# Windowed attention, gated feed-forward and routed expert layer with residual

A Trainium2 kernel in raw Bass, and a series of changes to it. Each change is traced through the code, then its result is given.

The kernel normalises 8192 tokens in 16 chunks of 512, turns each chunk, computes router logits from it and stores it to `xnT_dram`. It then runs 16 pairs of batches: the tensor engine computes windowed attention scores from bfloat16 parts in `stack_q` and `stack_k`, the attention values, the gated feed-forward and the output projection, while the scalar and vector engines evacuate PSUM, the Pool engine splits the q and k results in SBUF and the sync engine feeds the buffers. Short results share two PSUM banks whose uses alternate; `shared_out` counts the results written and `shared_used` counts the releases. After the pairs, 80 sorted tiles pass through the routed experts, are scattered to `back_dram`, and are added to `x_res`. Each engine runs its own stream, with explicit semaphore waits ordering one against another; `pass_wait` adds one to `waits_passed` between instructions.

## The inputs

The reference program's inputs, by name, type and shape:

~~~text
L0_attn_x: float32 [32, 256, 128]
L0_attn_Wq: float32 [128, 128]
L0_attn_bq: float32 [128]
L0_attn_Wk: float32 [128, 128]
L0_attn_bk: float32 [128]
L0_attn_Wv: float32 [128, 128]
L0_attn_bv: float32 [128]
L0_attn_Wo: float32 [128, 128]
L0_attn_bo: float32 [128]
L0_ffn_w_router: float32 [16, 128]
L0_ffn_gate_up_proj: float32 [16, 128, 512]
L0_ffn_down_proj: float32 [16, 256, 128]
L0_ffn_w_gate: float32 [256, 128]
L0_ffn_w_up: float32 [256, 128]
L0_ffn_w_down: float32 [128, 256]
~~~

## The kernel

This version passes the check below. Parts that the changes do not touch are left out, as marked.

~~~python
from contextlib import ExitStack
import concourse.bass as bass
import numpy as np
from concourse import mybir
F32, BF16 = mybir.dt.float32, mybir.dt.bfloat16
I32, U32 = mybir.dt.int32, mybir.dt.uint32
ALU = mybir.AluOpType
ACT = mybir.ActivationFunctionType
AX = mybir.AxisListType
P = 128
BATCHES, SEQ, D = 32, 256, 128
HEADS, DH, WINDOW = 16, 8, 32
EXPERTS, F = 16, 256
TOKENS = BATCHES * SEQ
TILES = TOKENS // P
PAIR = 2 * SEQ
PAIRS = TOKENS // PAIR
PT = PAIR // P
SORTED = TILES + EXPERTS
EPS = 1e-5
FAR = -float(2.0**100)
ROW = D + 4
PART_ROWS = [0, 8, 16, 64, 72, 80]
Q_PARTS = [0, 0, 1, 1, 0, 2]
K_PARTS = [0, 1, 0, 1, 2, 0]
FINE_ROWS = list(range(24, 64)) + list(range(88, 112))
BLOCK_ROWS = list(range(112, 120))
MAX_ROW = 120
ROWS_Q, ROWS_K = 120, 123
Q_ITEM = [(0, 0, 128), (128, 96, 160)]
K_ITEM = [(0, 0, 160), (128, 128, 128)]
ITEMS = 16
POST = {1: ("turn", 0), 3: ("turn", 1), 6: ("back", 0), 7: ("back", 1), 9: ("sum", 0), 10: ("sum", 1)}
EVEN = {11: ("gate", 0), 12: ("up", 0), 13: ("gate", 1), 14: ("up", 1)}
ODD = {11: ("q", 0), 12: ("k", 0), 13: ("v", 0), 14: ("v", 1)}
# ... lines 36 to 54 left out
SHARED = shared_bank_order()
SHARED_PER_PAIR = 22
class Step:
    def __init__(self, ahead=None):
        self.ahead = ahead
    def value(self, at_ref, per_pair):
        return at_ref if self.ahead is None else at_ref + self.ahead * per_pair
    def wait(self, eng, sem, at_ref, per_pair):
        if self.ahead is not None or at_ref > 0:
            eng.wait_ge(sem, self.value(at_ref, per_pair))
class Count:
    def __init__(self, eng, sem):
        self.eng, self.sem, self.n, self.extra = eng, sem, 0, None
    def link(self, ins):
        ins.then_inc(self.sem, 1)
        self.n += 1
        self.eng.wait_ge(self.sem, self.n if self.extra is None else self.extra + self.n)
    def enter(self, turn, per_turn):
        self.extra, self.start, self.per_turn = turn * per_turn, self.n, per_turn
    def leave(self, turns):
        assert self.n - self.start == self.per_turn, (self.n - self.start, self.per_turn)
        self.n, self.extra = self.start + turns * self.per_turn, None
def build(nc, x, wq, bq, wk, bk, wv, bv, wo, bo, wr, wgu, wdn, wg, wu, wd, cst, mask_q, mask_k, tok, out):
    ctx = ExitStack()
    with ctx:
        def sb(name, shape, dt=F32):
            return ctx.enter_context(nc.sbuf_tensor(name, shape, dt))
        def sem(name):
            return ctx.enter_context(nc.semaphore(name))
        xnT_dram = nc.dram_tensor("xnT_keep", [PAIRS, P, PAIR], F32).ap()
        sorted_dram = nc.dram_tensor("sorted_keep", [SORTED * P, ROW], F32).ap()
        back_dram = nc.dram_tensor("back_keep", [TOKENS, D], F32).ap()
# ... lines 87 to 131 left out
        def scratch(at, *shape):
            n = int(np.prod(shape))
            ap = gu_sb[:, at:at + n]
            return ap if len(shape) == 1 else ap.rearrange("p (a b) -> p a b", b=shape[1])
        E, T = EXPERTS, TILES
# ... lines 137 to 152 left out
        bank = [ctx.enter_context(nc.psum_tensor(f"bank{b}", [P, 512], F32)) for b in range(8)]
# ... lines 154 to 161 left out
        xnT_stored = [sem(f"xnT_stored{b}") for b in range(2)]
        logits_out, logits_done = sem("logits_out"), sem("logits_done")
        top_done, exp_top_done, counted, ranked, routed = (
            sem(n) for n in ("top_done", "exp_top_done", "counted", "ranked", "routed"))
        dve_own, pool_own = sem("dve_own"), sem("pool_own")
        send_made = sem("send_made")
        sent = [sem(f"sent{b}") for b in range(2)]
        experts_loaded = sem("experts_loaded")
        xnT_loaded = [sem(f"xnT_loaded{b}") for b in range(2)]
        parts_made = sem("parts_made")
        stack_loaded = [sem(f"stack_loaded{b}") for b in range(2)]
        first_out, max_taken = sem("first_out"), sem("max_taken")
        second_out, exp_done, att_added, att_taken = (
            sem(n) for n in ("second_out", "exp_done", "att_added", "att_taken"))
        shared_out = [sem(f"shared_out{b}") for b in range(2)]
        shared_used = [sem(f"shared_used{b}") for b in range(2)]
        max_split, max_loaded = sem("max_split"), sem("max_loaded")
        recip_done, tanh_done, bo_added = sem("recip_done"), sem("tanh_done"), sem("bo_added")
        row_loaded = [sem(f"row_loaded{r}") for r in range(8)]
        row_turned, rowT_done, gu_out, e_tanh_done, e_gated_done, h_done = (
            sem(n) for n in ("row_turned", "rowT_done", "gu_out", "e_tanh_done", "e_gated_done", "h_done"))
        h_turned, e_hT_done, y_out, y_done = (sem(n) for n in ("h_turned", "e_hT_done", "y_out", "y_done"))
        y_sent = [sem(f"y_sent{r}") for r in range(4)]
        back_loaded = [sem(f"back_loaded{r}") for r in range(4)]
        all_added, out_stored = sem("all_added"), sem("out_stored")
        block = ctx.enter_context(nc.Block())
        x_by_chunk = x.rearrange("(c k p) d -> c p k d", p=P, k=PT)
        out_by_chunk = out.rearrange("(c k p) d -> c p k d", p=P, k=PT)
        back_by_chunk = back_dram.rearrange("(c k p) d -> c p k d", p=P, k=PT)
        def shared(what, of, part, step):
            at = SHARED[(what, of, part)]
            return at % 2, step.value(at // 2, SHARED_PER_PAIR // 2)
        def shared_wait_free(eng, what, of, part, step):
            b, _ = shared(what, of, part, step)
            step.wait(eng, shared_used[b], SHARED[(what, of, part)] // 2, SHARED_PER_PAIR // 2)
            return b
        def shared_wait_out(eng, what, of, part, step):
            b, _ = shared(what, of, part, step)
            step.wait(eng, shared_out[b], SHARED[(what, of, part)] // 2 + 1, SHARED_PER_PAIR // 2)
            return b
        def shared_wait_used(eng, what, of, part, step):
            b, _ = shared(what, of, part, step)
            step.wait(eng, shared_used[b], SHARED[(what, of, part)] // 2 + 1, SHARED_PER_PAIR // 2)
        def over_pairs(eng, emit, count=None, per_turn=0):
            for i in (0, 1):
                emit(i, Step())
            with eng.Fori(0, 6) as turn:
                if count:
                    count.enter(turn, per_turn)
                for i in (2, 3):
                    emit(i, Step(turn * 2))
            if count:
                count.leave(6)
            for i in (14, 15):
                emit(i, Step())
        def over_sorted(eng, emit):
            for s in range(8):
                emit(s, None)
            with eng.Fori(0, SORTED // 8 - 2) as turn:
                for s in range(8, 16):
                    emit(s, turn * 8)
            for s in range(SORTED - 8, SORTED):
                emit(s, None)
        def pass_wait(eng):
            eng.sem_inc(waits_passed, 1)
        def plus(value, ahead, factor=1):
            return value if ahead is None else value + (ahead if factor == 1 else ahead * factor)
        def wait_count(eng, s, value, ahead):
            if ahead is not None or value > 0:
                eng.wait_ge(s, plus(value, ahead))
        @block.sync
        def _(sp):
            def load_x(c, half, b, to):
                if to is None or to > 0:
                    sp.wait_ge(x_loaded[b], half)
                    pass_wait(sp)
                sp.dma_start(x_res[:, bass.ds(c * PT, PT), :] if to is None else x_res[:, c * PT:c * PT + PT, :],
                             x_by_chunk[bass.ds(c, 1), :, :, :].rearrange("a p k d -> (a p) k d") if to is None else x_by_chunk[c]).then_inc(x_loaded[b], 16)
            for c in (0, 1):
                load_x(c, 0, c, 0)
            with sp.Fori(1, PAIRS // 2) as k:
                for b in range(2):
                    load_x(k * 2 + b, k * 16, b, None)
            sp.wait_ge(masks_loaded, 32)
            for b in range(2):
                for stack, mask in ((stack_q, mask_q_sb), (stack_k, mask_k_sb)):
                    sp.dma_start(stack[b][:, :, :].rearrange("p h (u n) -> p (h u) n", u=2),
                                 mask[:, :].unsqueeze(1).to_broadcast([P, 2 * HEADS, SEQ])).then_inc(stacks_masked, 16)
            def load_xnT(i, step):
                if i >= 2:
                    shared_wait_out(sp, "up", i - 2, 1, step)
                    pass_wait(sp)
                src = xnT_dram[i] if step.ahead is None else xnT_dram[bass.ds(step.ahead + i, 1), :, :].rearrange("a p n -> (a p) n")
                sp.dma_start(xnT[i % 2][:, :], src).then_inc(xnT_loaded[i % 2], 16)
            def stack_parts(i, step):
                step.wait(sp, parts_made, 2 * i + 2, 2)
                pass_wait(sp)
                step.wait(sp, second_out, 2 * ITEMS * (i - 1), 2 * ITEMS)
                pass_wait(sp)
                for stack, parts, which in ((stack_q, q_parts, Q_PARTS), (stack_k, k_parts, K_PARTS)):
                    for row, part in zip(PART_ROWS, which):
                        sp.dma_start(stack[i % 2][row:row + DH, :, :], parts[:, part, :]).then_inc(stack_loaded[i % 2], 16)
            def stack_max(n, step):
                shared_wait_used(sp, "max", n, 0, step)
                half = (n % 2) * SEQ
                for part in range(3):
                    sp.dma_start(stack_q[(n // 2) % 2][MAX_ROW + part:MAX_ROW + part + 1, :, half:half + SEQ],
                                 maxT[HEADS * part:HEADS * part + HEADS, :]).then_inc(max_loaded, 16)
            for b in range(2):
                sp.wait_ge(xnT_stored[b], 16 * (PAIRS // 2))
            sp.wait_ge(stacks_masked, 64)
            sp.wait_ge(logits_out, PAIRS)
            plain = Step()
            load_xnT(0, plain)
            load_xnT(1, plain)
            stack_parts(0, plain)
            stack_parts(1, plain)
            sp.wait_ge(routed, 1)
            sp.dma_start(gu_sb[:, :].rearrange("p (e f) -> p e f", e=EXPERTS), wgu.rearrange("e p f -> p e f")).then_inc(experts_loaded, 16)
            sp.dma_start(dn_sb[:, :].rearrange("p (e u d) -> p e u d", e=EXPERTS, u=2), wdn.rearrange("e (u p) d -> p e u d", p=P)).then_inc(experts_loaded, 16)
            stack_max(0, plain)
            def pair(i, step):
                if 1 <= i < PAIRS - 1:
                    stack_parts(i + 1, step)
                if i + 2 < PAIRS:
                    load_xnT(i + 2, step)
                stack_max(2 * i + 1, step)
                if i + 1 < PAIRS:
                    stack_max(2 * i + 2, step)
            over_pairs(sp, pair)
            sp.wait_ge(att_added, ITEMS * BATCHES)
            for b in range(2):
                sp.wait_ge(sent[b], 16 * TILES // 2)
            by_tile = sorted_dram.rearrange("(s p) c -> s p c", p=P)
            def load_row(s, ahead):
                if ahead is not None or s >= 8:
                    sp.wait_ge(y_sent[s % 4], plus((s - 8) // 4 * 16 + 16, ahead, 4))
                    pass_wait(sp)
                src = by_tile[s] if ahead is None else by_tile[bass.ds(ahead + s, 1), :, :].rearrange("a p c -> (a p) c")
                sp.dma_start(ring[:, s % 8, :], src).then_inc(row_loaded[s % 8], 16)
            over_sorted(sp, load_row)
            for r in range(4):
                sp.wait_ge(y_sent[r], 16 * SORTED // 4)
            def load_back(c, ahead):
                if ahead is not None:
                    sp.wait_ge(all_added, plus(c - 3, ahead))
                    pass_wait(sp)
                src = back_by_chunk[c] if ahead is None else back_by_chunk[bass.ds(ahead + c, 1), :, :, :].rearrange("a p k d -> (a p) k d")
                sp.dma_start(fetched[:, c % 4, :, :], src).then_inc(back_loaded[c % 4], 16)
            for c in range(4):
                load_back(c, None)
            with sp.Fori(0, PAIRS // 4 - 1) as turn:
                for c in range(4, 8):
                    load_back(c, turn * 4)
            sp.wait_ge(out_stored, 16 * PAIRS)
        @block.gpsimd
        def _(pool):
            own = Count(pool, pool_own)
            blank = send[:, 0:2, :, :].rearrange("p a b c -> p (a b) c")
            nc.gpsimd.memset(blank[:, :, 0:D], 0.0)
            nc.gpsimd.memset(blank[:, :, D:ROW].bitcast(I32), TOKENS).then_inc(blank_made, 1)
            own.link(nc.gpsimd.memset(neg_half[:, :], -0.5))
            for c in range(PAIRS):
# ... lines 325 to 332 left out
            def split(i):
                for k, (full, parts) in enumerate(((q32, q_parts), (k32, k_parts))):
                    shared_wait_used(pool, "qk"[k], i, 0, plain)
                    own.link(nc.gpsimd.tensor_tensor(full[:, :], full[:, :], parts[:, 0, :], ALU.subtract))
                    own.link(nc.gpsimd.tensor_scalar(parts[:, 1, :], full[:, :], 1.0, 0.0, ALU.mult, ALU.add))
                    nc.gpsimd.tensor_tensor(parts[:, 2, :], full[:, :], parts[:, 1, :], ALU.subtract).then_inc(parts_made, 1)
# ... lines 339 to 359 left out
            def add_bo(i):
                for n in (2 * i, 2 * i + 1):
                    for qt in range(2):
                        shared_wait_used(pool, "sum", n, qt, plain)
                t = slice(i * PT, i * PT + PT)
                nc.gpsimd.tensor_tensor(x_res[:, t, :], x_res[:, t, :], bo_sb[:, :].unsqueeze(1).to_broadcast([P, PT, D]),
                                        ALU.add).then_inc(bo_added, 1)
# ... lines 367 to 374 left out
            add_bo(PAIRS - 1)
            def send_back(s, ahead):
                pool.wait_ge(y_done, plus(s + 1, ahead))
                pass_wait(pool)
                nc.gpsimd.indirect_dma_start(
                    back_dram, bass.IndirectOffsetOnAxis(ring[:, s % 8, D:D + 1].bitcast(U32), 0),
                    e_y[:, s % 4, :], None, bounds_check=TOKENS - 1, oob_is_err=False).then_inc(y_sent[s % 4], 16)
            over_sorted(pool, send_back)
        @block.scalar
        def _(act):
            act.dma_start(cst_sb[:, :], cst).then_inc(const_loaded, 16)
            act.dma_start(wr_sb[:, :], wr).then_inc(const_loaded, 16)
            act.dma_start(mask_q_sb[:, :], mask_q).then_inc(masks_loaded, 16)
            act.dma_start(mask_k_sb[:, :], mask_k).then_inc(masks_loaded, 16)
            loads = [(wq_sb[:, :], wq), (wk_sb[:, :], wk), (wv_sb[:, :], wv), (wo_sb[:, :], wo), (wg_sb[:, :], wg),
                     (wu_sb[:, :], wu), (wd_sb[:, :].rearrange("p (u d) -> p u d", u=2), wd.rearrange("(u p) d -> p u d", p=P)),
                     (bq_sb[:, :], bq), (bk_sb[:, :], bk), (bv_sb[:, :], bv.to_broadcast([P, D])),
                     (bo_sb[:, :], bo.to_broadcast([P, D])), (tok_sb[:, :], tok)]
            for dst, src in loads:
                act.dma_start(dst, src).then_inc(weights_loaded, 16)
            def take_xnT(c, b, half, runtime):
                act.wait_ge(xn_turned, c + 1)
                if runtime:
                    act.wait_ge(logits_out, c - 1)
                    act.wait_ge(xnT_stored[b], half * 16)
                act.activation(xnT[b][:, :], first_bank[b][:, :], ACT.Copy).then_inc(xnT_done, 1)
                act.wait_ge(xnT_done, c + 1)
                dst = xnT_dram[bass.ds(c, 1), :, :].rearrange("a p n -> (a p) n") if runtime else xnT_dram[c]
                act.dma_start(dst, xnT[b][:, :]).then_inc(xnT_stored[b], 16)
            def take_logits(c, b, runtime):
                act.wait_ge(logits_out, c + 1)
                dst = logits[:, bass.ds(c * PT, PT), :] if runtime else logits[:, c * PT:c * PT + PT, :]
                act.activation(dst, second_bank[b][:, 0:PT * E].rearrange("p (t e) -> p t e", e=E), ACT.Copy).then_inc(logits_done, 1)
# ... lines 408 to 422 left out
            def take_qk(what, i, step):
                b = shared_wait_out(act, what, i, 0, step)
                if what == "q":
                    step.wait(act, parts_made, 2 * i, 2)
                    if i >= 1:
                        step.wait(act, stack_loaded[(i - 1) % 2], 192 * ((i - 1) // 2 + 1), 96)
                full, parts, scale, bias = ((q32, q_parts, DH**-0.5, bqs) if what == "q" else (k32, k_parts, 1.0, bk_sb))
                act.activation(parts[:, 0, :], shared_bank[b][:, :], ACT.Identity, bias=bias[:, :], scale=scale)
                act.activation(full[:, :], shared_bank[b][:, :], ACT.Identity, bias=bias[:, :], scale=scale).then_inc(shared_used[b], 1)
            def take_max(n, step):
                b = shared_wait_out(act, "max", n, 0, step)
                step.wait(act, max_loaded, 48 * n, 96)
                act.activation(maxT[:, :], shared_bank[b][0:3 * HEADS, 0:SEQ // 2].bitcast(BF16), ACT.Copy).then_inc(shared_used[b], 1)
            def take_att(n, half, step):
                step.wait(act, att_added, ITEMS * n + 8 * (half + 1), 2 * ITEMS)
                for qt in range(2 if n >= 1 else 0):
                    shared_wait_out(act, "turn", n - 1, qt, step)
                act.activation(att[:, 2 * half:2 * half + 2, :].rearrange("p s n -> p (s n)"), att_bank[half][:, :],
                               ACT.Copy).then_inc(att_taken, 1)
            def batch(n, i, step, items=True):
                for j in range(ITEMS + 2):
                    if items and j < ITEMS:
                        width = K_ITEM[j % 2][2]
                        step.wait(act, second_out, ITEMS * n + j + 1, 2 * ITEMS)
                        step.wait(act, att_added, ITEMS * n + j - 3, 2 * ITEMS)
                        act.activation(probs[:, j % 4, :, 0:width],
                                       second_bank[j % 2][:, :].rearrange("p (u w) -> p u w", u=2)[:, :, 0:width],
                                       ACT.Exp).then_inc(exp_done, 1)
                    if j == 0 and n >= 1:
                        take_att(n - 1, 1, step)
                    if j == 11 and items:
                        take_att(n, 0, step)
                    if n >= 1 and j in (7, 8):
                        qt = j - 7
                        b = shared_wait_out(act, "back", n - 1, qt, step)
                        if n >= 2:
                            shared_wait_used(act, "sum", n - 2, qt, step)
                        act.activation(att_nT[:, qt, :], shared_bank[b][:, 0:P], ACT.Copy).then_inc(shared_used[b], 1)
                    if items and n % 2 == 0 and j in (12, 14):
                        f = (j - 12) // 2
                        b = shared_wait_out(act, "gate", i, f, step)
                        if i + f >= 1:
                            shared_wait_used(act, "gate", i + f - 1, 1 - f, step)
                        act.activation(th[:, :], shared_bank[b][:, :], ACT.Tanh, scale=0.5).then_inc(tanh_done, 1)
                    if items and n % 2 == 1 and i + 2 < PAIRS and j in (12, 13):
                        take_qk("q" if j == 12 else "k", i + 2, step)
                if items and n + 1 < BATCHES:
                    take_max(n + 1, step)
# ... lines 471 to 475 left out
            def pair(i, step):
                batch(2 * i, i, step)
                batch(2 * i + 1, i, step)
# ... lines 479 to 481 left out
                def take_row(s):
                    wait_count(act, row_turned, s + 1, ahead)
                    wait_count(act, gu_out, s - 1, ahead)
                    act.activation(rowT[:, s % 2, :], second_bank[s % 2][:, 0:P], ACT.Copy).then_inc(rowT_done, 1)
# ... lines 486 to 492 left out
                def take_h(s):
                    wait_count(act, h_turned, s + 1, ahead)
                    wait_count(act, y_out, s - 1, ahead)
                    act.activation(e_hT[:, s % 2, :], att_bank[s % 2][:, 0:F], ACT.Copy, scale=0.5).then_inc(e_hT_done, 1)
# ... lines 497 to 505 left out
        def _(pe):
            pe.wait_ge(const_loaded, 32)
            def norm_chunk(c, b, runtime):
# ... lines 509 to 517 left out
                for k in range(PT):
                    last = nc.tensor.matmul(second_bank[b][:, k * E:(k + 1) * E], xnT[b][:, k * P:(k + 1) * P],
                                            wr_sb[:, :], start=True, stop=True)
                last.then_inc(logits_out, 1)
            norm_chunk(0, 0, False)
            norm_chunk(1, 1, False)
# ... lines 524 to 528 left out
            def project(what, i, step):
                b = shared_wait_free(pe, what, i, 0, step)
                step.wait(pe, xnT_loaded[i % 2], 16 * (i // 2 + 1), 8)
                nc.tensor.matmul(shared_bank[b][:, :], (wq_sb if what == "q" else wk_sb)[:, :], xnT[i % 2][:, :],
                                 start=True, stop=True).then_inc(shared_out[b], 1)
            def project_v(i, half, step):
                b = shared_wait_free(pe, "v", i, half, step)
                for k in (2 * half, 2 * half + 1):
                    last = nc.tensor.matmul(shared_bank[b][:, (k % 2) * D:(k % 2 + 1) * D], xnT[i % 2][:, k * P:(k + 1) * P],
                                            wv_sb[:, :], start=True, stop=True)
                last.then_inc(shared_out[b], 1)
            def gate_up(what, i, f, step):
                b = shared_wait_free(pe, what, i, f, step)
                w = wg_sb if what == "gate" else wu_sb
                last = nc.tensor.matmul(shared_bank[b][:, :], w[:, f * P:(f + 1) * P], xnT[i % 2][:, :], start=True, stop=True)
                last.then_inc(shared_out[b], 1)
            def first_scores(n, j, step):
                (q0, k0, width), i = Q_ITEM[j % 2], n // 2
                if j == 0 and n % 2 == 0:
                    step.wait(pe, stack_loaded[i % 2], 192 * (i // 2 + 1), 96)
                step.wait(pe, max_taken, ITEMS * n + j - 1, 2 * ITEMS)
                at = (n % 2) * SEQ
                for u in range(2):
# ... lines 552 to 556 left out
            def second_scores(n, j, step):
                (k0, q0, width), i = K_ITEM[j % 2], n // 2
                if j == 0:
                    step.wait(pe, max_loaded, 48 * (n + 1), 96)
                step.wait(pe, exp_done, ITEMS * n + j - 1, 2 * ITEMS)
                at = (n % 2) * SEQ
                for u in range(2):
                    h = 2 * (j // 2) + u
                    last = nc.tensor.matmul(second_bank[j % 2][:, u * 256:u * 256 + width],
                                            stack_k[i % 2][0:ROWS_K, h, at + k0:at + k0 + P],
                                            stack_q[i % 2][0:ROWS_K, h, at + q0:at + q0 + width], start=True, stop=True)
                last.then_inc(second_out, 1)
            def add_values(n, j, step):
                (_, q0, width), i = K_ITEM[j % 2], n // 2
                step.wait(pe, exp_done, ITEMS * n + j + 1, 2 * ITEMS)
                if j == 0:
                    if n % 2 == 0:
                        for half in range(2):
                            shared_wait_used(pe, "v", i, half, step)
                    step.wait(pe, att_taken, 2 * n - 1, 4)
                if j == 8:
                    step.wait(pe, att_taken, 2 * n, 4)
                for u in range(2):
                    h = 2 * (j // 2) + u
                    row, col = 32 * (h % 4), SEQ * (h // 4 % 2) + q0
                    last = nc.tensor.matmul(att_bank[h // 8][row:row + DH + 1, col:col + width],
                                            v_sb[i % 2][:, 2 * (n % 2) + j % 2, h, :], probs[:, j % 4, u, 0:width],
                                            start=(j % 2 == 0), stop=(j % 2 == 1), skip_group_check=True)
                last.then_inc(att_added, 1)
            def turn(n, qt, step):
                b = shared_wait_free(pe, "turn", n, qt, step)
                step.wait(pe, att_taken, 2 * n + 2, 4)
                for s in range(4):
                    last = nc.tensor.transpose(shared_bank[b][:, s * P:(s + 1) * P], att[:, s, qt * P:(qt + 1) * P], ident)
                last.then_inc(shared_out[b], 1)
            def back(n, qt, step):
                b = shared_wait_free(pe, "back", n, qt, step)
                assert SHARED[("back", n, qt)] == SHARED[("turn", n, qt)] + 2
                nc.tensor.transpose(shared_bank[b][:, 0:P], att_n[:, qt, :], ident).then_inc(shared_out[b], 1)
            def sum_rest(n, qt, step):
                b = shared_wait_free(pe, "sum", n, qt, step)
                assert SHARED[("sum", n, qt)] == SHARED[("back", n, qt)] + 2
                for f in range(2):
                    assert (SHARED[("sum", n // 2 * 2, 0)] - SHARED[("up", n // 2, f)]) % 2 == 0
                nc.tensor.matmul(shared_bank[b][:, 0:D], att_nT[:, qt, :], wo_sb[:, :], start=True, stop=False)
                at = (n % 2) * SEQ + qt * P
                for f in range(2):
                    last = nc.tensor.matmul(shared_bank[b][:, 0:D], hT[:, f, at:at + P], wd_sb[:, f * D:(f + 1) * D],
                                            start=False, stop=(f == 1))
                last.then_inc(shared_out[b], 1)
            def turn_max(n, step):
                step.wait(pe, max_split, n + 1, 2)
                b = shared_wait_free(pe, "max", n, 0, step)
                pass_wait(pe)
                view = shared_bank[b][:, :].bitcast(BF16)
                for qt in range(2):
                    last = nc.tensor.transpose(view[0:3 * HEADS, qt * P:(qt + 1) * P],
                                               max_parts[:, qt, :, :].rearrange("p a h -> p (a h)"), ident_bf[:, :])
                last.then_inc(shared_out[b], 1)
            post = {"turn": turn, "back": back, "sum": sum_rest}
            plain = Step()
# ... lines 618 to 629 left out
            def batch(n, i, step):
                for j in range(ITEMS + 2):
                    if j < ITEMS:
                        if n + 1 < BATCHES:
                            first_scores(n + 1, j, step)
                        second_scores(n, j, step)
                    if j >= 2:
                        add_values(n, j - 2, step)
                    if j < ITEMS:
                        if j in POST and n >= 1:
                            post[POST[j][0]](n - 1, POST[j][1], step)
                        if n % 2 == 0 and j in EVEN:
                            gate_up(EVEN[j][0], i, EVEN[j][1], step)
                        if n % 2 == 1 and j in ODD:
                            what, part = ODD[j]
                            if what == "v" and i + 1 < PAIRS:
                                project_v(i + 1, part, step)
                            elif what in "qk" and i + 2 < PAIRS:
                                project(what, i + 2, step)
                if n + 1 < BATCHES:
                    turn_max(n + 1, step)
            def pair(i, step):
                batch(2 * i, i, step)
                batch(2 * i + 1, i, step)
# ... lines 654 to 663 left out
                def turn_row(s):
                    if ahead is None:
                        pe.wait_ge(row_loaded[s % 8], 16 * (s // 8 + 1))
                    else:
                        pe.wait_ge(row_loaded[s % 8], ahead * 2 + 16 * (s // 8 + 1))
                    wait_count(pe, rowT_done, s - 1, ahead)
                    nc.tensor.transpose(second_bank[s % 2][:, 0:P], ring[:, s % 8, 0:D], ident).then_inc(row_turned, 1)
                def turn_h(s):
                    wait_count(pe, h_done, s + 1, ahead)
                    wait_count(pe, e_hT_done, s - 1, ahead)
                    for f in range(2):
                        last = nc.tensor.transpose(att_bank[s % 2][:, f * P:(f + 1) * P], e_h[:, s % 2, f * P:(f + 1) * P], ident)
                    last.then_inc(h_turned, 1)
                def down(s):
                    wait_count(pe, e_hT_done, s + 1, ahead)
                    wait_count(pe, y_done, s - 1, ahead)
                    for f in range(2):
                        last = nc.tensor.matmul(shared_bank[s % 2][:, 0:D], e_hT[:, s % 2, f * P:(f + 1) * P],
                                                dn_sb[:, bass.ds(experts[s] * (2 * D) + f * D, D)], start=(f == 0), stop=(f == 1))
                    last.then_inc(y_out, 1)
# ... lines 684 to 701 left out
        def _(dve):
# ... lines 703 to 719 left out
            def norm(c, b, ring4, runtime):
                dve.wait_ge(rstd_done, c + 1)
                if runtime or c >= 2:
                    dve.wait_ge(xn_turned, c - 1)
                for k in range(PT):
                    t = c * PT + k
                    src = x_res[:, bass.ds(t, 1), :].rearrange("p a d -> p (a d)") if runtime else x_res[:, t, :]
                    r = rstd[:, bass.ds(t, 1)] if runtime else rstd[:, t:t + 1]
                    last = nc.vector.tensor_scalar(xn[b][:, k, :], src, moments[:, ring4, k, 0:1], r, ALU.subtract, ALU.mult)
                last.then_inc(xn_done, 1)
# ... lines 730 to 741 left out
            def take_v(i, half, step):
                b = shared_wait_out(dve, "v", i, half, step)
                dst = v_sb[i % 2][:, 2 * half:2 * half + 2, :, 0:DH]
                for k in range(2):
                    last = nc.vector.tensor_tensor(v_sb[i % 2][:, 2 * half + k, :, 0:DH],
                                                   shared_bank[b][:, k * D:(k + 1) * D].rearrange("p (h d) -> p h d", d=DH),
                                                   bv_sb[:, :].rearrange("p (h d) -> p h d", d=DH), ALU.add)
                last.then_inc(shared_used[b], 1)
            def over_experts(ap):
                return ap.unsqueeze(2).to_broadcast([P, T, E])
            def over_tiles(ap):
                return ap.unsqueeze(1).to_broadcast([P, T, E])
# ... lines 754 to 802 left out
            def take_first(n, j, step):
                width = Q_ITEM[j % 2][2]
                step.wait(dve, first_out, ITEMS * n + j + 1, 2 * ITEMS)
                nc.vector.tensor_reduce(neg_max[:, j % 2, 2 * (j // 2):2 * (j // 2) + 2],
                                        first_bank[j % 2][:, :].rearrange("p (u w) -> p u w", u=2)[:, :, 0:width],
                                        AX.X, ALU.max, negate=True).then_inc(max_taken, 1)
            def split_max(n, step):
                step.wait(dve, max_taken, ITEMS * (n + 1), 2 * ITEMS)
                if n >= 1:
                    b, _ = shared("max", n - 1, 0, step)
                    step.wait(dve, shared_out[b], SHARED[("max", n - 1, 0)] // 2 + 1, SHARED_PER_PAIR // 2)
                own.link(nc.vector.tensor_copy(max_parts[:, :, 0, :], neg_max[:, :, :]))
                own.link(nc.vector.tensor_tensor(neg_max[:, :, :], neg_max[:, :, :], max_parts[:, :, 0, :], ALU.subtract))
                own.link(nc.vector.tensor_copy(max_parts[:, :, 1, :], neg_max[:, :, :]))
                nc.vector.tensor_tensor(max_parts[:, :, 2, :], neg_max[:, :, :], max_parts[:, :, 1, :],
                                        ALU.subtract).then_inc(max_split, 1)
            def normalise(n, qt, step):
                b = shared_wait_out(dve, "turn", n, qt, step)
                heads = shared_bank[b][:, :].rearrange("p (h r) -> p h r", r=32)
                nc.vector.reciprocal(recip[:, qt, :], heads[:, :, DH]).then_inc(recip_done, 1)
                step.wait(dve, recip_done, 2 * n + qt + 1, 4)
                if n >= 1:
                    bb, _ = shared("back", n - 1, qt, step)
                    step.wait(dve, shared_out[bb], SHARED[("back", n - 1, qt)] // 2 + 1, SHARED_PER_PAIR // 2)
                nc.vector.tensor_tensor(att_n[:, qt, :].rearrange("p (h d) -> p h d", d=DH), heads[:, :, 0:DH],
                                        recip[:, qt, :].unsqueeze(2).to_broadcast([P, HEADS, DH]), ALU.mult).then_inc(shared_used[b], 1)
            def add_rest(n, qt, step):
                b = shared_wait_out(dve, "sum", n, qt, step)
                if n % 2 == 0 and qt == 0:
                    step.wait(dve, send_made, n // 2 + 1, 1)
                t = 2 * n + qt
                at = x_res[:, t, :] if step.ahead is None else x_res[:, bass.ds(step.ahead * PT + t, 1), :].rearrange("p a d -> p (a d)")
                nc.vector.tensor_tensor(at, shared_bank[b][:, 0:D], at, ALU.add).then_inc(shared_used[b], 1)
            def gate(i, f, step):
                bg = shared_wait_out(dve, "gate", i, f, step)
                step.wait(dve, tanh_done, 2 * i + f + 1, 2)
                nc.vector.scalar_tensor_tensor(gated[:, :], th[:, :], 1.0, shared_bank[bg][:, :], ALU.add, ALU.mult).then_inc(shared_used[bg], 1)
                shared_wait_used(dve, "gate", i, f, step)
                bu = shared_wait_out(dve, "up", i, f, step)
                assert i == 0 or SHARED[("up", i, 0)] == SHARED[("sum", 2 * i - 1, 1)] + 2
                nc.vector.scalar_tensor_tensor(hT[:, f, :], gated[:, :], 0.5, shared_bank[bu][:, :], ALU.mult, ALU.mult).then_inc(shared_used[bu], 1)
            def batch(n, i, step, items=True):
                for j in range(ITEMS):
                    if items and n + 1 < BATCHES:
                        take_first(n + 1, j, step)
                    if n >= 1 and j in (2, 4):
                        normalise(n - 1, (j - 2) // 2, step)
                    if n >= 1 and j in (10, 11):
                        add_rest(n - 1, j - 10, step)
                    if items and n % 2 == 0 and j in (13, 15):
                        gate(i, (j - 13) // 2, step)
                    if items and n % 2 == 1 and i + 1 < PAIRS and j in (14, 15):
                        take_v(i + 1, j - 14, step)
                if items and n + 1 < BATCHES:
                    split_max(n + 1, step)
# ... lines 858 to 860 left out
            def pair(i, step):
                batch(2 * i, i, step)
                batch(2 * i + 1, i, step)
# ... lines 864 to 872 left out
                def take_y(s):
                    wait_count(dve, y_out, s + 1, ahead)
                    if ahead is not None or s >= 4:
                        dve.wait_ge(y_sent[s % 4], plus(s // 4 * 16, ahead, 4))
                    nc.vector.tensor_copy(e_y[:, s % 4, :], shared_bank[s % 2][:, 0:D]).then_inc(y_done, 1)
# ... lines 878 to 884 left out
            def add_back(c, ahead):
                if ahead is None:
                    dve.wait_ge(back_loaded[c % 4], 16 * (c // 4 + 1))
                    at = x_res[:, c * PT:c * PT + PT, :]
                else:
                    dve.wait_ge(back_loaded[c % 4], ahead * 4 + 16 * (c // 4 + 1))
                    at = x_res[:, bass.ds(ahead * PT + c * PT, PT), :]
                nc.vector.tensor_tensor(at, at, fetched[:, c % 4, :, :], ALU.add).then_inc(all_added, 1)
            with dve.Fori(0, PAIRS // 4) as turn:
                for c in range(4):
                    add_back(c, turn * 4)
def constants():
    import ml_dtypes
    p = np.arange(P)
    rev = np.broadcast_to(EXPERTS - np.arange(EXPERTS), (P, EXPERTS))
    steps128 = np.broadcast_to(P * np.arange(TILES), (P, TILES))
    tile_no = np.broadcast_to(np.arange(SORTED), (P, SORTED))
    cst = np.concatenate([np.eye(P), p[:, None] < p[None, :], rev, steps128, tile_no], 1).astype(np.float32)
    mask_q, mask_k = np.zeros((P, SEQ), np.float32), np.zeros((P, SEQ), np.float32)
    pos = np.arange(SEQ)
    blk, off = pos // WINDOW, pos % WINDOW
    for r, row in enumerate(FINE_ROWS):
        parity, key = r // WINDOW, r % WINDOW
        allowed = np.where(blk % 2 == parity, key <= off, key > off)
        mask_q[row] = np.where(allowed, 0.0, FAR)
        mask_k[row] = (blk % 2 == parity) & (off == key)
    for b, row in enumerate(BLOCK_ROWS):
        mask_q[row] = np.where((b == blk) | (b == blk - 1), 0.0, FAR)
        mask_k[row] = blk == b
    mask_k[MAX_ROW:MAX_ROW + 3] = 1.0
    tok = (np.arange(TILES)[None, :] * P + p[:, None]).astype(np.int32)
    return cst, mask_q.astype(ml_dtypes.bfloat16), mask_k.astype(ml_dtypes.bfloat16), tok
def kernel(**inputs):
    import concourse.bacc as _bacc
    from concourse.bass_utils import run_bass_kernel_spmd as _run
    g = {k.removeprefix("L0_"): np.asarray(v) for k, v in inputs.items()}
    def by_dim_then_head(w):
        return w.reshape(HEADS, DH, -1).swapaxes(0, 1).reshape(D, -1)
    cst, mask_q, mask_k, tok = constants()
    arrays = {
        "x": g["attn_x"].reshape(TOKENS, D),
        "wq": by_dim_then_head(g["attn_Wq"]).T, "bq": by_dim_then_head(g["attn_bq"]),
        "wk": by_dim_then_head(g["attn_Wk"]).T, "bk": by_dim_then_head(g["attn_bk"]),
        "wv": g["attn_Wv"].T, "bv": g["attn_bv"].reshape(1, D),
        "wo": g["attn_Wo"].T, "bo": g["attn_bo"].reshape(1, D),
        "wr": g["ffn_w_router"].T, "wgu": g["ffn_gate_up_proj"], "wdn": g["ffn_down_proj"],
        "wg": g["ffn_w_gate"].T, "wu": g["ffn_w_up"].T, "wd": g["ffn_w_down"].T,
        "cst": cst, "mask_q": mask_q, "mask_k": mask_k, "tok": tok,
    }
    nc = _bacc.Bacc("TRN2", target_bir_lowering=False, num_devices=1)
    args, given = [], {}
    for name, a in arrays.items():
        given[f"in_{name}"] = a = np.ascontiguousarray(a)
        args.append(nc.dram_tensor(f"in_{name}", list(a.shape), mybir.dt.from_np(a.dtype), kind="ExternalInput").ap())
    out = nc.dram_tensor("out_0", [TOKENS, D], F32, kind="ExternalOutput").ap()
    build(nc, *args, out)
    r = _run(nc, [given], core_ids=[0])
    return r.results[0]["out_0"].reshape(BATCHES, SEQ, D)
~~~

## The check

Each version is built for the chip and then run in the instruction-level simulator with its race detector on. The run must end, and the outputs must be finite and agree with the reference within bounds. A version can fail by a data race (a PSUM bank conflict among them), a semaphore race, a deadlock, NaN or inf, wrong values, a read of memory that it has not written, or a refusal by the build. The simulator fills memory that was never written with NaN and refuses most reads of bytes that still belong to an earlier tile.

## Change 1, to the kernel above

~~~diff
--- before.py
+++ after.py
@@ -234,7 +234,6 @@
             def load_x(c, half, b, to):
                 if to is None or to > 0:
                     sp.wait_ge(x_loaded[b], half)
-                    pass_wait(sp)
                 sp.dma_start(x_res[:, bass.ds(c * PT, PT), :] if to is None else x_res[:, c * PT:c * PT + PT, :],
                              x_by_chunk[bass.ds(c, 1), :, :, :].rearrange("a p k d -> (a p) k d") if to is None else x_by_chunk[c]).then_inc(x_loaded[b], 16)
             for c in (0, 1):
@@ -250,12 +249,10 @@
             def load_xnT(i, step):
                 if i >= 2:
                     shared_wait_out(sp, "up", i - 2, 1, step)
-                    pass_wait(sp)
                 src = xnT_dram[i] if step.ahead is None else xnT_dram[bass.ds(step.ahead + i, 1), :, :].rearrange("a p n -> (a p) n")
                 sp.dma_start(xnT[i % 2][:, :], src).then_inc(xnT_loaded[i % 2], 16)
             def stack_parts(i, step):
                 step.wait(sp, parts_made, 2 * i + 2, 2)
-                pass_wait(sp)
                 step.wait(sp, second_out, 2 * ITEMS * (i - 1), 2 * ITEMS)
                 pass_wait(sp)
                 for stack, parts, which in ((stack_q, q_parts, Q_PARTS), (stack_k, k_parts, K_PARTS)):
~~~

The change removes three pass_wait calls from the sync engine: those in load_x and load_xnT, and the one between the two waits of stack_parts. Two things are to be checked: whether the parts_made and second_out waits, now adjacent, both hold back the DMAs into stack_q and stack_k, and whether the waits in load_x and load_xnT alone hold back the DMAs after them.

`split` raises `parts_made` twice per pair, so `2 * i + 2` is reached when both part tiles of pair i are complete. `second_out` rises 16 times per batch, and `2 * ITEMS * (i - 1)` covers every batch through 2i - 3, the last to read `stack_q[i % 2]` and `stack_k[i % 2]` for pair i - 2. Both counts only rise. The Trainium skill (DMA: Bandwidth & Descriptors) has semaphore waits made on the issuing sequencer before dispatch, so the DMAs follow both waits.

`pass_wait` is `eng.sem_inc(waits_passed, 1)` and holds nothing back. In `load_x`, load k on a semaphore still waits for 16k, the sum of the k loads before it, and fills its own slice of `x_res`. `load_xnT(i)` waits for the second "up" of pair i - 2. `EVEN` puts it at j = 14, after that pair's projections and gate matmuls, and matmuls complete in program order, so every reader of `xnT[i % 2]` is through. For i below 2, `sp.wait_ge(logits_out, PAIRS)` stands in front.

Verdict: it passes the check.

Result: the version passed the check.

## Change 2, to the kernel above

~~~diff
--- before.py
+++ after.py
@@ -595,9 +595,9 @@
                 nc.tensor.transpose(shared_bank[b][:, 0:P], att_n[:, qt, :], ident).then_inc(shared_out[b], 1)
             def sum_rest(n, qt, step):
                 b = shared_wait_free(pe, "sum", n, qt, step)
-                assert SHARED[("sum", n, qt)] == SHARED[("back", n, qt)] + 2
+                shared_wait_used(pe, "back", n, qt, step)
                 for f in range(2):
-                    assert (SHARED[("sum", n // 2 * 2, 0)] - SHARED[("up", n // 2, f)]) % 2 == 0
+                    shared_wait_used(pe, "up", n // 2, f, step)
                 nc.tensor.matmul(shared_bank[b][:, 0:D], att_nT[:, qt, :], wo_sb[:, :], start=True, stop=False)
                 at = (n % 2) * SEQ + qt * P
                 for f in range(2):
~~~

The change replaces two build-time assertions in sum_rest with tensor-engine waits on shared_used for the release of "back" and the releases of both "up" results. Two things are to be checked: whether the awaited shared_used counts are reached without any engine first needing the matmuls behind these waits, and whether they guarantee that att_nT and both halves of hT are written before sum_rest reads them.

`POST`, `EVEN`, `ODD` and `turn_max` give 22 alternating bank uses per pair in the loop; the other pairs leave out only uses before 6 or after 16. Counted from 0 at the pair's first, "up" of pair i is uses 7 and 9, "back" of batch 2i is 13 and 14, and "sum" is 15 and 16. With a the index of a sum, `shared_wait_free` asks for a // 2 releases. Its "back" has index a - 2, so the new wait asks for (a - 2) // 2 + 1, the same count on the same bank. At qt = 0 of batch 2i the "up" indices are a - 8 and a - 6, which ask for a // 2 - 3 and a // 2 - 2 on that bank. All three are already met. Later sums of the pair repeat "up" counts already passed, and counts only rise, so no engine is asked for anything new.

The "back" release is attached to the scalar engine's write of `att_nT[:, qt, :]`, and each "up" release to the vector engine's write of `hT[:, f, :]`. A bank is reused only after its previous release, so reaching these counts means that those writes have completed before the matmuls read them.

Verdict: it passes the check.

Result: the version passed the check.

## Change 3, to the kernel above

~~~diff
--- before.py
+++ after.py
@@ -3,7 +3,7 @@
 import numpy as np
 from concourse import mybir
 F32, BF16 = mybir.dt.float32, mybir.dt.bfloat16
-I32, U32 = mybir.dt.int32, mybir.dt.uint32
+I32, U32, U16 = mybir.dt.int32, mybir.dt.uint32, mybir.dt.uint16
 ALU = mybir.AluOpType
 ACT = mybir.ActivationFunctionType
 AX = mybir.AxisListType
@@ -384,8 +384,8 @@
         def _(act):
             act.dma_start(cst_sb[:, :], cst).then_inc(const_loaded, 16)
             act.dma_start(wr_sb[:, :], wr).then_inc(const_loaded, 16)
-            act.dma_start(mask_q_sb[:, :], mask_q).then_inc(masks_loaded, 16)
-            act.dma_start(mask_k_sb[:, :], mask_k).then_inc(masks_loaded, 16)
+            act.dma_start(mask_q_sb[:, :].bitcast(U16), mask_q).then_inc(masks_loaded, 16)
+            act.dma_start(mask_k_sb[:, :].bitcast(U16), mask_k).then_inc(masks_loaded, 16)
             loads = [(wq_sb[:, :], wq), (wk_sb[:, :], wk), (wv_sb[:, :], wv), (wo_sb[:, :], wo), (wg_sb[:, :], wg),
                      (wu_sb[:, :], wu), (wd_sb[:, :].rearrange("p (u d) -> p u d", u=2), wd.rearrange("(u p) d -> p u d", p=P)),
                      (bq_sb[:, :], bq), (bk_sb[:, :], bk), (bv_sb[:, :], bv.to_broadcast([P, D])),
@@ -894,7 +894,6 @@
                 for c in range(4):
                     add_back(c, turn * 4)
 def constants():
-    import ml_dtypes
     p = np.arange(P)
     rev = np.broadcast_to(EXPERTS - np.arange(EXPERTS), (P, EXPERTS))
     steps128 = np.broadcast_to(P * np.arange(TILES), (P, TILES))
@@ -913,7 +912,8 @@
         mask_k[row] = blk == b
     mask_k[MAX_ROW:MAX_ROW + 3] = 1.0
     tok = (np.arange(TILES)[None, :] * P + p[:, None]).astype(np.int32)
-    return cst, mask_q.astype(ml_dtypes.bfloat16), mask_k.astype(ml_dtypes.bfloat16), tok
+    mask_q, mask_k = ((m.view(np.uint32) >> 16).astype(np.uint16) for m in (mask_q, mask_k))
+    return cst, mask_q, mask_k, tok
 def kernel(**inputs):
     import concourse.bacc as _bacc
     from concourse.bass_utils import run_bass_kernel_spmd as _run
~~~

The change builds the two masks on the host as the upper 16 bits of their float32 words, passes them as uint16, and loads them through uint16 views of mask_q_sb and mask_k_sb. Two things are to be checked: whether every mask value keeps its exact bfloat16 pattern under the shift, and whether each DMA's two sides agree in dtype and shape while later readers still see bfloat16.

The masks are `np.zeros((P, SEQ), np.float32)` and receive three values: 0.0, 1.0 and `FAR`, which is minus 2 to the power 100. Their float32 words are 0x00000000, 0x3F800000 and 0xF1800000; for `FAR` the exponent field is 100 + 127 = 227, or 0xE3. The lower 16 bits are zero in all three, so the shift leaves 0x0000, 0x3F80 and 0xF180. bfloat16 is the upper half of a float32, so these are the exact patterns and nothing is rounded.

`mybir.dt.from_np` gives the DRAM tensors dtype uint16, and `a.shape` gives them [128, 256]. The scalar engine issues these loads, and the Trainium skill (DMA: Bandwidth & Descriptors) allows casts only from GpSimd, so both sides must agree. `.bitcast(U16)` turns the 2-byte bfloat16 tile into a uint16 view of the same 128 by 256 elements, making the load a plain copy. The sync engine's later DMAs read `mask[:, :]` without the view, as bfloat16, after `masks_loaded` reaches 32 as before.

Verdict: it passes the check.

Result: the version passed the check.

## Change 4, to the kernel above

~~~diff
--- before.py
+++ after.py
@@ -839,7 +839,9 @@
                 nc.vector.scalar_tensor_tensor(gated[:, :], th[:, :], 1.0, shared_bank[bg][:, :], ALU.add, ALU.mult).then_inc(shared_used[bg], 1)
                 shared_wait_used(dve, "gate", i, f, step)
                 bu = shared_wait_out(dve, "up", i, f, step)
-                assert i == 0 or SHARED[("up", i, 0)] == SHARED[("sum", 2 * i - 1, 1)] + 2
+                if f == 0 and i >= 1:
+                    bb, _ = shared("sum", 2 * i - 1, 1, step)
+                    step.wait(dve, shared_out[bb], SHARED[("sum", 2 * i - 1, 1)] // 2 + 1, SHARED_PER_PAIR // 2)
                 nc.vector.scalar_tensor_tensor(hT[:, f, :], gated[:, :], 0.5, shared_bank[bu][:, :], ALU.mult, ALU.mult).then_inc(shared_used[bu], 1)
             def batch(n, i, step, items=True):
                 for j in range(ITEMS):
~~~

The change replaces an assertion in gate with a vector-engine wait, at f == 0 and i >= 1, on shared_out for the second "sum" of batch 2 * i - 1. Two things are to be checked: whether the tensor engine reaches that shared_out count without needing the hT write behind the wait, and whether neither half of hT is overwritten before sum_rest has read it.

In batch 2i the tensor engine issues the second "sum" of batch 2i - 1 at j = 10, the first "gate" at 11 and the first "up" at 12. With a the index of that sum, "up" has index a + 2 and lies on the same bank. `shared_wait_out` for "up", one line earlier, asks `shared_out` for (a + 2) // 2 + 1; the new wait asks the same semaphore for a // 2 + 1, one less. The vector engine has already passed that count, so the wait cannot block. The bank before "up" is released by `add_rest` at j = 11, ahead of `gate` at j = 13 in the vector stream.

`hT` of pair i - 1 is read by four sums, from batches 2i - 2 and 2i - 1, and that second sum is the last. The Trainium skill (TensorE: Matmul & The Clock Gate) has matmuls complete in program order, so its increment shows all four finished. `hT[:, 0, :]` is written behind this wait. `hT[:, 1, :]` follows at j = 15 of the same stream, so neither half is overwritten early.

Verdict: it passes the check.

Result: the version passed the check.

## Change 5, on top of change 1

~~~diff
--- before.py
+++ after.py
@@ -234,6 +234,7 @@
             def load_x(c, half, b, to):
                 if to is None or to > 0:
                     sp.wait_ge(x_loaded[b], half)
+                    pass_wait(sp)
                 sp.dma_start(x_res[:, bass.ds(c * PT, PT), :] if to is None else x_res[:, c * PT:c * PT + PT, :],
                              x_by_chunk[bass.ds(c, 1), :, :, :].rearrange("a p k d -> (a p) k d") if to is None else x_by_chunk[c]).then_inc(x_loaded[b], 16)
             for c in (0, 1):
@@ -249,10 +250,12 @@
             def load_xnT(i, step):
                 if i >= 2:
                     shared_wait_out(sp, "up", i - 2, 1, step)
+                    pass_wait(sp)
                 src = xnT_dram[i] if step.ahead is None else xnT_dram[bass.ds(step.ahead + i, 1), :, :].rearrange("a p n -> (a p) n")
                 sp.dma_start(xnT[i % 2][:, :], src).then_inc(xnT_loaded[i % 2], 16)
             def stack_parts(i, step):
                 step.wait(sp, parts_made, 2 * i + 2, 2)
+                pass_wait(sp)
                 step.wait(sp, second_out, 2 * ITEMS * (i - 1), 2 * ITEMS)
                 pass_wait(sp)
                 for stack, parts, which in ((stack_q, q_parts, Q_PARTS), (stack_k, k_parts, K_PARTS)):
@@ -267,7 +270,6 @@
             for b in range(2):
                 sp.wait_ge(xnT_stored[b], 16 * (PAIRS // 2))
             sp.wait_ge(stacks_masked, 64)
-            sp.wait_ge(logits_out, PAIRS)
             plain = Step()
             load_xnT(0, plain)
             load_xnT(1, plain)
@@ -293,7 +295,6 @@
             def load_row(s, ahead):
                 if ahead is not None or s >= 8:
                     sp.wait_ge(y_sent[s % 4], plus((s - 8) // 4 * 16 + 16, ahead, 4))
-                    pass_wait(sp)
                 src = by_tile[s] if ahead is None else by_tile[bass.ds(ahead + s, 1), :, :].rearrange("a p c -> (a p) c")
                 sp.dma_start(ring[:, s % 8, :], src).then_inc(row_loaded[s % 8], 16)
             over_sorted(sp, load_row)
@@ -302,7 +303,6 @@
             def load_back(c, ahead):
                 if ahead is not None:
                     sp.wait_ge(all_added, plus(c - 3, ahead))
-                    pass_wait(sp)
                 src = back_by_chunk[c] if ahead is None else back_by_chunk[bass.ds(ahead + c, 1), :, :, :].rearrange("a p k d -> (a p) k d")
                 sp.dma_start(fetched[:, c % 4, :, :], src).then_inc(back_loaded[c % 4], 16)
             for c in range(4):
~~~

The change restores the three pass_wait calls in load_x, load_xnT and stack_parts, and removes the sync engine's logits_out wait and the pass_wait calls in load_row and load_back. Two things are to be checked: whether the router matmuls have finished reading xnT before load_xnT overwrites it, and whether the y_sent and all_added waits alone protect ring and fetched from early reuse.

`take_xnT` copies chunk c into `xnT[b]`, then stores the tile by a DMA that raises `xnT_stored[b]`. The router matmuls of `norm_chunk` read the same tile on the tensor engine and raise `logits_out`. One tile thus has two readers that signal separately. Sixteen chunks alternate over two tiles, so chunk 15 is the last in `xnT[1]`.

In front of `load_xnT(1, plain)` the sync engine now waits for `xnT_stored[b]` at 128, eight stores per tile, and `stacks_masked` at 64; with i = 1 the `shared_wait_out` is skipped. The `logits_out` wait in `take_xnT` asks for c - 1, which is 14 for chunk 15. Neither counts chunk 15's router matmuls. When its store lands, the DMA writes pair 1's 512 columns into `xnT[1]`, unordered against those reads.

`load_row(s)` still waits for the send of row s - 8, and `load_back(c)` for addition c - 3, which is `add_back(c - 4)`; the removed increments guarded neither slot. The router can therefore read pair 1's values for chunk 15.

Verdict: it fails with a data race.

Result: the version failed with a data race.

~~~text
RaceCondition: Single-core race (core 0)
WRITE(xnT1) without proper synchronization with prior op READ(xnT1) which is PE instruction #125, but this WRITE is only synchronized with PE instructions through #124. The current op is SDMA packets on HWDGE queue of SP (qSPDynamicHW) engines 0,1,2,3,4,5,6,7,8,9,10,11,12,13,14,15 (#21 on engine 0).
Prior Instruction I-2791 :  PE Matmult wait:S[logits_done]>=R[PE_tmp_2763] out=[dt.float32@bank3_set:[[512, 128], [1, 16]]] in=[dt.float32@wr_sb_set:[[16, 128], [1, 16]], dt.float32@xnT1_set:[[512, 128], [1, 128]]] start_tensor_calc=True stop_tensor_calc=True tile_size=(128, 128) tile_position=(0, 0) 
[cut]
~~~
